# A change to a kernel

A Trainium2 kernel in raw Bass. Each change is traced through the code before it is run; then its result is given, and at the end why.

## The inputs

From the reference program:

~~~python
kernel_name = 'mk_recurrent_d1_jaxref_r4_6749d9'
~~~

The reference program's inputs, by name, type and shape:

~~~text
L0_attn_x: float32 [8, 512, 512]
L0_attn_Wq: float32 [512, 512]
L0_attn_bq: float32 [512]
L0_attn_Wk: float32 [512, 512]
L0_attn_bk: float32 [512]
L0_attn_Wv: float32 [512, 512]
L0_attn_bv: float32 [512]
L0_attn_Wo: float32 [512, 512]
L0_attn_bo: float32 [512]
L0_ffn_SU_ug: float32 [512]
L0_ffn_SU_dp: float32 [2048]
L0_ffn_Wscale_ug: float32 [4096]
L0_ffn_Wscale_dp: float32 [512]
L0_ffn_W_up: float32 [2048, 512]
L0_ffn_W_gate: float32 [2048, 512]
L0_ffn_W_down: float32 [512, 2048]
~~~

## The kernel

This version passes the check below. Parts that the changes do not touch are left out, as marked.

~~~python
from contextlib import ExitStack
import concourse.bass as bass
from concourse import mybir
F32 = mybir.dt.float32
F16 = mybir.dt.float16
BF16 = mybir.dt.bfloat16
I32 = mybir.dt.int32
ALU = mybir.AluOpType
ACT = mybir.ActivationFunctionType
AX_X = mybir.AxisListType.X
REDUCE_MAX = bass.bass_isa.ReduceOp.max
P = 128
CHUNKS, T, D = 8, 512, 512
F = 2048
HEAD_DIM = D // 16
KB = D // P
TB = T // P
NI = F // P
EPS = 1e-5
PAIRS = CHUNKS // 2
FP = NI // 2
QKV_GROUPS = 6
GROUPS = QKV_GROUPS + 2 * FP
LOADS = GROUPS + 2 * (KB + 1)
RING = (1, 2, 3, 4, 0)
X_SCALE = 256.0
TOP, TOP_SUM = 14, 12
TINY, TINY_ROOT = 27, 77
TINY_SQUARE = 2.0 ** -100
EXPONENT = 0x7F800000
ROOT_BITS = 127 << 22
INVERSE_ROOT_BITS, NEWTON_STEPS = 0x5F3759DF, 3
MARGIN = 1.02
BK, BV, BQ, SU_UG, SU_DP, WS_GATE, WS_UP, BO, WS_DOWN = 0, 4, 8, 12, 16, 32, 48, 64, 68
VECS = 72
K, V, Q, O = range(4)
IS_GATE, IS_UP = 3, 4
GATE, UP = 0, 1
HI, LO = 0, 1
B11, B21, B22, T1, T2, T3, T4 = range(7)
B12 = T1
PLAIN_B = ((B11, B12), (B21, B22))
S1, S2, S3, S4, A11, A12, A22 = range(7)
P1, P6, P7, P4, P5, P3, P2 = range(7)
FACTORS = ((A11, B11), (S2, T2), (S3, T3), (A22, T4), (S1, T1), (S4, B22), (A12, B21))
CHAIN_BANKS, LEFT_BANKS, RIGHT_BANKS = (0, 1), (2, 3), (4, 5)
FIRST_BLOCKS = ((0, B11), (0, B21), (1, B11), (1, B21), (0, B12), (0, B22), (1, B12), (1, B22))
FIRST_CHUNKS = (0, 1)
X_BANKS = {(0, B11): 4, (0, B21): 5, (1, B11): 6, (1, B21): 7, (0, B12): 1, (0, B22): 3, (1, B12): 4, (1, B22): 5}
FIRST_ORDER = (0, 2, 1, 3)
ROW_OF, CHUNK_OF = (0, 1, 1, 0), (0, 1, 0, 1)
TILE_OF = tuple(2 * r + c for r, c in zip(ROW_OF, CHUNK_OF))
C11, C22, C21, C12 = range(4)
PLAIN_BANKS = (0, 1, 2, 3)
FOLD_BANK, DOWN_FOLD_BANK, NORM_BANK = (4, 5), (6, 7), 7
D_BANK = (7, 0, 1, 2)
R_BANK = (3, 4, 5, 6)
QUADS = (0, 2, 1, 3)
DOWN_FROM, DOWN_EVERY = 20, 16
SCALE_DOWN_AT, FOLD_DOWN_AT, TAKE_DOWN_AT = 4, (7, 9, 11, 13), (9, 11, 13, 14)
DOWN_HIGH_AT, DOWN_LOW_AT = 14, 15
S_TILES = (27, 43, 59, 72, 76, 80, 84)
S_EARLY = len(S_TILES)
S_RING = S_EARLY + 5
S_LATE_FROM = 5
STATS_AT = (16, 18)
FLY_AT = {6: ((0, 0),), 7: ((0, 1), (1, 0), (1, 1))}
FOLD_HIGH_AT, FOLD_LOW_AT = {(12, 0): 0, (13, 1): 0}, {(12, 0): 0, (15, 1): 0}
for _i in range(1, FP):
    if _i >= 2:
        FLY_AT[8 * _i + 8], FLY_AT[8 * _i + 9] = ((_i, 0),), ((_i, 1),)
    FOLD_HIGH_AT[8 * _i + 11, 0], FOLD_HIGH_AT[8 * _i + 15, 1] = _i, _i
    FOLD_LOW_AT[8 * _i + 13, 0], FOLD_LOW_AT[8 * _i + 16, 1] = _i, _i
FOLD_AT, TAKE_FOLD_AT, UG_LOW_AT = {18: 0, 19: 1}, {19: 0, 20: 1}, {20: 0, 21: 1}
for _q in range(2, 4 * FP):
    FOLD_AT[2 * _q + 16], TAKE_FOLD_AT[2 * _q + 17], UG_LOW_AT[2 * _q + 18] = _q, _q, _q
SQUARE_AT = (3, 3, 4, 4, 5, 5, 6, 7)
NORM_AT = (6, 7, 8, 8, 9, 10, 10, 11)
EARLY_STORES = (3, 5)
def kind_of(g):
    return g % 3 if g < QKV_GROUPS else IS_GATE + (g - QKV_GROUPS) % 2
ON_ACT = (K, Q, IS_GATE)
def tiles_before(p, g):
    return 4 * (p * sum(kind_of(j) in ON_ACT for j in range(GROUPS)) + sum(kind_of(j) in ON_ACT for j in range(g)))
def nth(p, g):
    return GROUPS * (p - 1) + g
def group_order(g):
    if g == 0:
        return [(0, P1), (0, P2), (0, P6), (0, P5), (0, P7), (1, P1)]
    head = [(g - 1, P4), (g, P6), (g - 1, P3), (g, P2), (g, P7)]
    if g < GROUPS - 1:
        return head + [(g + 1, P1), (g, P5)]
    return head + [(g, P5), (g, P4), (g, P3)]
ORDER = [at for g in range(GROUPS) for at in group_order(g)]
def products_to(p, g, m):
    return len(ORDER) * (p - 1) + ORDER.index((g, m)) + 1
def down_of(n):
    e, at = divmod(n - DOWN_FROM, DOWN_EVERY)
# ... lines 99 to 106 left out
def build(nc, x, x_t, wk_t, wv_t, wq_t, wo_t, ug_t, down_t, vecs, ident_in, hada_in, signs_in, out):
    scr_g = nc.dram_tensor("scr_g", (GROUPS, P, 4096), F16, kind="Internal").ap()
    scr_f = nc.dram_tensor("scr_f", (2 * FP, P, 1024), F32, kind="Internal").ap()
    scr_d = nc.dram_tensor("scr_d", (KB, P, KB, 1024), F16, kind="Internal").ap()
    scr_m = nc.dram_tensor("scr_m", (2, 2 * TB, P), F32, kind="Internal").ap()
    scr_o = nc.dram_tensor("scr_o", (P, 4096), F16, kind="Internal").ap()
    with ExitStack() as ctx_stack:
        def sb(name, shape, dt=F32):
            return ctx_stack.enter_context(nc.sbuf_tensor(name, shape, dt))
        def sem(name):
            return ctx_stack.enter_context(nc.semaphore(name))
        h_all = sb("h_all", [P, FP * 2048])
        raw_ug = h_all[:, :].rearrange("p (i m k n) -> p i m k n", i=FP, m=2, k=KB)
        h_late = h_all[:, 2048 * (FP - 2):].bitcast(F16)
        h = h_all[:, :].bitcast(F16).rearrange("p (i t s n) -> p i t s n", i=FP, t=4, s=2)
        ring = sb("ring", [P, 5, 4096], F16)
        xops = sb("xops", [P, 2, 2, 7, 512], F16)
        work = sb("work", [P, 14, 512])
        x_ln, t_sums = work[:, 0:8, :], work[:, 8:12, :]
        spread = work[:, 8:12, :].rearrange("p (m c) n -> p m c n", m=2)
        ctx = sb("ctx", [P, 9, 512])
        x_res = sb("x_res", [P, TB, 512])
        gate_g = sb("gate_g", [P, 2, 512])
        s_f = sb("s_f", [P, 2, 512])
        gates = sb("gates", [P, TB, 512])
        ident, hada = sb("ident", [P, P]), sb("hada", [P, P])
        signs = sb("signs", [P, P], F16)
        vec = sb("vec", [P, VECS])
        raw_attn = [ctx[:, 0:4, :], ctx[:, 5:9, :], x_res[:, :, :]]
        raw_o = x_res[:, :, :]
        fly = x_res[:, :, :].rearrange("p a n -> p (a n)").rearrange("p (m a b n) -> p m a b n", m=2, a=2, b=2)
        down_squares = x_res[:, 0:2, :].bitcast(BF16).rearrange("p a n -> p (a n)").rearrange("p (r n) -> p r n", r=KB)
        def attn_unkept():
            return ring[:, 4, 0:2048].bitcast(BF16)
        def squares(i):
            return (s_f, gate_g, gates[:, 0:2, :], gates[:, 2:4, :])[i % 4].rearrange("p a n -> p (a n)").bitcast(BF16)
        def stats_in(t):
            return (s_f if t < 2 else gate_g)[:, t % 2, :]
        def stage(q):
            return (s_f if q % 4 < 2 else gate_g)[:, q % 2, :]
        amax = sb("amax", [P, 12])
        amax_all = sb("amax_all", [P, 12])
        M_SU, M_GATE, M_UP, M_COEF, M_DOWN = 4, 5, 6, 7, 8
        norms = sb("norms", [P, 2 * NI])
        minus_half = sb("minus_half", [P, 2 * TB])
        ones = sb("ones", [P, 1], BF16)
        pw = sb("pw", [P, NI])
        s_attn, i_attn = sb("s_attn", [P, 4]), sb("i_attn", [P, 4])
        bv_in = sb("bv_in", [P, KB])
        s_ugw, i_ugw = sb("s_ugw", [P, 4]), sb("i_ugw", [P, 4])
        s_ug, s_w, i_ug, i_w = s_ugw[:, 0:2], s_ugw[:, 2:4], i_ugw[:, 0:2], i_ugw[:, 2:4]
        su_out = sb("su_out", [P, 2, KB])
        su2, bound = sb("su2", [P, 1]), sb("bound", [P, NI])
        s_h, i_h = sb("s_h", [P, NI]), sb("i_h", [P, NI])
        gate_out, up_out = sb("gate_out", [P, NI]), sb("up_out", [P, NI])
        coef_down = sb("coef_down", [P, NI])
        coef_e = sb("coef_e", [P, NI])
        s_d, i_d, d_out = sb("s_d", [P, KB]), sb("i_d", [P, KB]), sb("d_out", [P, KB])
        stats = sb("stats", [P, 2 * TB, 6])
        mean_var = sb("mean_var", [P, 2 * TB, 2])
        var_eps, rstd = sb("var_eps", [P, 2 * TB]), sb("rstd", [P, 2 * TB])
        newton = sb("newton", [P, 2 * TB])
        mean_root = sb("mean_root", [P, 2, 2 * TB])
        ctx_max, ctx_max_all = sb("ctx_max", [P, 9]), sb("ctx_max_all", [P, 1])
        s_c, i_c = sb("s_c", [P, 1]), sb("i_c", [P, 1])
        o_in, o_out = sb("o_in", [P, 1]), sb("o_out", [P, 1])
        bank = [ctx_stack.enter_context(nc.psum_tensor(f"bank{i}", [P, 512], F32)) for i in range(8)]
        ident_loaded, vec_loaded, hada_loaded = sem("ident_loaded"), sem("vec_loaded"), sem("hada_loaded")
        x_first_loaded = [sem(f"x_first_loaded{t}") for t in range(2 * TB)]
        x_t_loaded = [sem(f"x_t_loaded{c}") for c in range(2)]
        stats_loaded, stats_taken = sem("stats_loaded"), sem("stats_taken")
        mean_root_made, mean_root_stored, spread_loaded = sem("mean_root_made"), sem("mean_root_stored"), sem("spread_loaded")
        attn_raw_loaded = [sem(f"attn_raw_loaded{m}") for m in range(4)]
        ug_loaded = [sem(f"ug_loaded{i}") for i in range(FP)]
        d_loaded = [sem(f"d_loaded{e}") for e in range(KB)]
        d_stored = [sem(f"d_stored{e}") for e in range(KB)]
        slot_loaded = [sem(f"slot_loaded{s}") for s in range(5)]
        piece_stored = [sem(f"piece_stored{s}") for s in range(3)]
        stage_stored = [sem(f"stage_stored{s}") for s in range(4)]
        s_loaded, s_stored = sem("s_loaded"), sem("s_stored")
        s_late_stored = [sem(f"s_late_stored{s}") for s in range(2)]
        o_stored = sem("o_stored")
        x_res_loaded = [sem(f"x_res_loaded{t}") for t in range(TB)]
        out_stored = [sem(f"out_stored{t}") for t in range(TB)]
        prep_step = sem("prep_step")
        halves_set, ones_set = sem("halves_set"), sem("ones_set")
        attn_squared, attn_bounded, attn_scaled = sem("attn_squared"), sem("attn_bounded"), sem("attn_scaled")
        squared, normed = sem("squared"), sem("normed")
        norms_read = sem("norms_read")
        max_ready, max_all_ready = sem("max_ready"), sem("max_all_ready")
        flown_hi, flown_split = sem("flown_hi"), sem("flown_split")
        coef_ready, su_ready, flown = sem("coef_ready"), sem("su_ready"), sem("flown")
        fold_done, stage_made = sem("fold_done"), sem("stage_made")
        attn_hi, ug_hi, piece_made = sem("attn_hi"), sem("ug_hi"), sem("piece_made")
        s_summed, s_hi, s_made = sem("s_summed"), sem("s_hi"), sem("s_made")
        d_squared, d_bounded, d_flown = sem("d_squared"), sem("d_bounded"), sem("d_flown")
        d_folded, d_scaled, d_hi, d_made = sem("d_folded"), sem("d_scaled"), sem("d_hi"), sem("d_made")
        o_max_ready, o_bounded, o_scaled = sem("o_max_ready"), sem("o_bounded"), sem("o_scaled")
        o_hi, o_made = sem("o_hi"), sem("o_made")
        var_ready, rstd_ready, xn_ready, xp_done = sem("var_ready"), sem("rstd_ready"), sem("xn_ready"), sem("xp_done")
        x_hi, t_made = sem("x_hi"), sem("t_made")
        x_made, x_half, x_ready = sem("x_made"), sem("x_half"), sem("x_ready")
        plain_done, product_done = sem("plain_done"), sem("product_done")
        copied, summed = sem("copied"), sem("summed")
        act_tiles, phi_made, kv_made, scanned = sem("act_tiles"), sem("phi_made"), sem("kv_made"), sem("scanned")
        ctx_made = sem("ctx_made")
        ctx_max_ready, ctx_max_all_ready, ctx_split = sem("ctx_max_ready"), sem("ctx_max_all_ready"), sem("ctx_split")
        h_made, h_hi, h_ready = sem("h_made"), sem("h_hi"), sem("h_ready")
        quad_done, o_done = sem("quad_done"), sem("o_done")
        gate_ready, o_read, out_ready = sem("gate_ready"), sem("o_read"), sem("out_ready")
        block = ctx_stack.enter_context(nc.Block())
        def half_slot(n):
            return ring[:, n // 2, 2048 * (n % 2):2048 * (n % 2) + 2048]
        def first_piece(n):
            return half_slot(n % 3).rearrange("p (s k r n) -> p s k r n", s=2, k=KB, r=2)
        def sum_part(n, a):
            if n < S_RING:
                return half_slot(3 + a)
            at = 3 if a == 2 and n % 2 else a
            return h_late[:, 2048 * at:2048 * at + 2048]
        def s_raw(n):
            return sum_part(n, 0).bitcast(F32).rearrange("p (k r n) -> p k r n", k=KB, r=2)
        def s_sum(n):
            return sum_part(n, 1).bitcast(F32).rearrange("p (o k n) -> p o k n", o=4, k=2)
        def s_out(n):
            return sum_part(n, 2).rearrange("p (s m) -> p s m", s=2)
        def weight_of(slot, s, b, kk):
            if b < A11:
                return ring[:, slot, 2048:4096].rearrange("p (s o k n) -> p s o k n", s=2, o=4, k=2)[:, s, b, kk, :]
            plain = ring[:, slot, 0:2048].rearrange("p (s k r n) -> p s k r n", s=2, k=KB, r=2)
            return plain[:, s, kk + (0 if b == A11 else 2), 1 if b == A22 else 0, :]
        def quad(slot):
            return ring[:, slot, :].rearrange("p (e k s n) -> p e k s n", e=KB, k=KB, s=2)
        def o_weight(slot):
            return ring[:, slot, :].rearrange("p (k s n) -> p k s n", k=KB, s=2)
        def raw_down(e):
            return ring[:, 3 + e % 2, :].bitcast(F32).rearrange("p (k n) -> p k n", k=NI)
        def free_tokens(b0, b1, dt):
            return xops[:, :, :, b0:b1, :].rearrange("p a s b n -> p (a s) (b n)").bitcast(dt)
        fly_down = free_tokens(T3, T4 + 1, F32).rearrange("p r (k n) -> p r k n", k=KB)
        fly_first = free_tokens(T3, T4 + 1, F32).rearrange("p (m a) (b n) -> p m a b n", m=2, b=2)
        flown_high = free_tokens(T2, T3, F16)
        def flown_low(i, m):
# ... lines 250 to 264 left out
        def plain_bank(g, j):
            return bank[PLAIN_BANKS[(4 * g + j) % len(PLAIN_BANKS)]]
        def chain_bank(g):
            return bank[CHAIN_BANKS[g % 2]]
        def left_bank(g):
            return bank[LEFT_BANKS[g % 2]]
        def right_bank(g):
            return bank[RIGHT_BANKS[g % 2]]
        def wait_taken(eng, p, g, j):
# ... lines 274 to 276 left out
            elif kind == V:
# ... lines 278 to 280 left out
        def wait_free(eng, p, g, j):
# ... lines 282 to 288 left out
            elif kind in (V, Q):
                eng.wait_ge(ctx_made, 8 * p + 4 * ((g - 3) // 3) + j + 1)
            elif kind == IS_GATE:
# ... lines 292 to 304 left out
        def _(sp):
            def store_stage(q):
# ... lines 307 to 309 left out
                sp.dma_start(dst, stage(q)).then_inc(stage_stored[q % 4], 16)
# ... lines 311 to 313 left out
            def load_down(e):
                if e == 1:
                    sp.wait_ge(attn_squared, 3)
                elif e >= 2:
                    sp.wait_ge(d_stored[e - 2], 16)
                sp.dma_start(raw_down(e), down_t[e, :, :, :]).then_inc(d_loaded[e], 16)
            def store_down(e):
                sp.wait_ge(d_made, e + 1)
                src = made_down(e).rearrange("p (q k) s n -> p q (k s n)", q=KB)
                sp.dma_start(scr_d[:, :, e, :].rearrange("q p n -> p q n"), src).then_inc(d_stored[e], 16)
            def load_first_quad(n):
# ... lines 325 to 327 left out
                elif n >= 2:
# ... lines 329 to 331 left out
            def wait_used(p, n):
# ... lines 333 to 335 left out
                elif q < KB:
                    sp.wait_ge(quad_done, KB * (2 * p + cc) + q + 1)
                else:
                    sp.wait_ge(o_done, TB * (2 * p + cc + 1))
            def load(p, n):
# ... lines 341 to 344 left out
                elif slot in (3, 4):
                    sp.wait_ge(quad_done, 7 + slot - 3)
                elif slot == 0:
                    sp.wait_ge(o_done, 2 * TB)
# ... lines 349 to 357 left out
                elif q < KB:
# ... lines 359 to 373 left out
            def load_res(c):
                for t in range(TB):
                    if c:
                        sp.wait_ge(out_stored[t], 16 * c)
                    else:
                        sp.wait_ge(o_made, 1)
                    sp.dma_start(x_res[:, t, :], x_t[c, :, t, :]).then_inc(x_res_loaded[t], 16)
            def store(c):
                for t in range(TB):
                    sp.wait_ge(out_ready, 4 * c + t + 1)
                    sp.dma_start(out[c, t * P:(t + 1) * P, :], x_res[:, t, :]).then_inc(out_stored[t], 16)
            for c in FIRST_CHUNKS:
                for t in range(TB):
                    sp.dma_start(x_ln[:, TB * c + t, :], x[c, t * P:(t + 1) * P, :]) \
                        .then_inc(x_first_loaded[TB * c + t], 16)
                if c == FIRST_CHUNKS[0]:
                    sp.dma_start(ident[:, :], ident_in).then_inc(ident_loaded, 16)
            for m, w in ((K, wk_t), (V, wv_t), (Q, wq_t)):
                sp.dma_start(raw_attn[m], w).then_inc(attn_raw_loaded[m], 16)
                if m == K:
                    sp.dma_start(vec[:, :], vecs).then_inc(vec_loaded, 16)
            sp.dma_start(hada[:, :], hada_in).then_inc(hada_loaded, 16)
            sp.dma_start(signs[:, :], signs_in).then_inc(hada_loaded, 16)
            for i in range(FP):
                sp.dma_start(raw_ug[:, i, :, :, :], ug_t[i, :, :, :, :]).then_inc(ug_loaded[i], 16)
                if i in EARLY_STORES:
                    store_piece(EARLY_STORES.index(i))
            load_down(0)
            load_down(1)
            for n in range(GROUPS):
                if n >= QKV_GROUPS:
                    store_stage(2 * (n - QKV_GROUPS))
                    store_stage(2 * (n - QKV_GROUPS) + 1)
                if n >= len(EARLY_STORES):
                    store_piece(n)
                if n in (10, 13, 17, 21):
                    e = (n - 9) // 4
                    store_down(e)
                    if e < 2:
                        load_down(e + 2)
                if n == GROUPS - 3:
                    sp.wait_ge(flown, FP)
                    sp.dma_start(raw_o, wo_t).then_inc(attn_raw_loaded[O], 16)
            load_first_quad(0)
            load_first_quad(1)
            load_x(1)
            load_first_quad(2)
            load_first_quad(3)
            sp.wait_ge(o_made, 1)
            sp.dma_start(scr_o, ring[:, 0, :]).then_inc(o_stored, 16)
            load_res(0)
            for n in range(KB, 2 * KB - 1):
                load_first_quad(n)
                if n == KB:
                    spread_stats(1)
            store(0)
            load_res(1)
            load_first_quad(2 * KB - 1)
            for p in range(1, PAIRS):
                for n in range(LOADS):
                    load(p, n)
                    if n == len(RING) - 1:
                        store(2 * p - 1)
                        load_res(2 * p)
                    if n == GROUPS + 4 and p < PAIRS - 1:
                        load_x(p + 1)
                        spread_stats(p + 1)
                store(2 * p)
                load_res(2 * p + 1)
            store(CHUNKS - 1)
            for t in range(TB):
                sp.wait_ge(out_stored[t], 16 * CHUNKS)
        @block.gpsimd
        def _(pool):
            pool.memset(minus_half[:, :], -0.5).then_inc(halves_set, 1)
            pool.wait_ge(halves_set, 1)
            def rstd_of(p):
# ... lines 451 to 454 left out
            def load_stats(p, c):
                if c:
                    pool.wait_ge(stats_taken, 2 * p - 1)
                elif p == 1:
                    pool.wait_ge(piece_made, GROUPS)
                    for s in range(4):
                        pool.wait_ge(stage_stored[s], 16 * FP)
                else:
                    pool.wait_ge(out_ready, 8 * p - 8)
# ... lines 464 to 469 left out
            def down_bound(e):
                pool.wait_ge(d_squared, e + 1)
                all_max(M_DOWN + e, M_DOWN + e + 1).then_inc(d_bounded, 1)
            def load_blocks(n):
                if n == S_RING:
                    pool.wait_ge(quad_done, 2 * KB)
                elif n:
# ... lines 477 to 482 left out
                else:
                    for q in (2 * (n - QKV_GROUPS), 2 * (n - QKV_GROUPS) + 1):
                        pool.wait_ge(stage_stored[q % 4], 16 * (q // 4 + 1))
# ... lines 486 to 523 left out
        def _(act):
# ... lines 525 to 530 left out
            def first_x_high(a):
                kk, b = FIRST_BLOCKS[a]
                act.wait_ge(xp_done, a + 1)
                src = bank[X_BANKS[kk, b]]
# ... lines 535 to 550 left out
            def attn_high(n):
# ... lines 552 to 554 left out
                act.activation(first_piece(n)[:, HI, :, :, :], attn_rows(raw_attn[m], n // 3), ACT.Copy,
                               scale=s_attn[:, m:m + 1]).then_inc(attn_hi, 1)
# ... lines 557 to 562 left out
            def ug_high(n, second):
                q, k0 = 2 * (n - QKV_GROUPS) + second, 0 if second else 2
                act.wait_ge(fold_done, q + 1)
                if q < 4:
                    act.wait_ge(normed, FP)
                else:
                    act.wait_ge(stage_stored[q % 4], 16 * (q // 4))
# ... lines 570 to 572 left out
                for k in range(2):
                    at, m = slice(256 * k, 256 * k + 256), (n - QKV_GROUPS) % 2
                    last = act.activation(stage(q)[:, at], bank[FOLD_BANK[q % 2]][:, at], ACT.Copy,
                                          scale=su_out[:, m, k0 + k:k0 + k + 1])
# ... lines 577 to 581 left out
            def fold_high(i, m):
# ... lines 583 to 586 left out
                act.activation(flown_high[:, 2 * m:2 * m + 2, :],
                               raw_ug[:, i, m, :, :].rearrange("p (r k) n -> p r (k n)", r=2), ACT.Copy,
                               scale=s_w[:, m:m + 1]).then_inc(flown_hi, 1)
            def s_high(n):
# ... lines 591 to 593 left out
                elif 0 < n < S_RING:
                    act.wait_ge(s_stored, 16 * n)
                src = s_sum(n).rearrange("p o k n -> p (o k n)")
                if n < QKV_GROUPS:
                    last = act.activation(s_out(n)[:, HI, :], src, ACT.Copy, scale=s_attn[:, n % 3:n % 3 + 1])
# ... lines 599 to 601 left out
            def square_down(e):
                act.wait_ge(d_loaded[e], 16)
                act.wait_ge(flown, 2 * e + 2)
                if e:
                    act.wait_ge(d_squared, e)
                else:
                    act.wait_ge(piece_made, QKV_GROUPS)
                act.activation(down_squares, raw_down(e).rearrange("p (r k) n -> p r (k n)", r=KB), ACT.Square,
                               accum_out=amax[:, M_DOWN + e:M_DOWN + e + 1]).then_inc(d_squared, 1)
# ... lines 611 to 617 left out
            def o_high():
# ... lines 619 to 622 left out
                act.activation(o_weight(0)[:, :, HI, :], raw_o, ACT.Copy, scale=s_attn[:, O:O + 1]).then_inc(o_hi, 1)
# ... lines 624 to 628 left out
            def take_k_or_q(p, g, j):
# ... lines 630 to 636 left out
                act.activation(exp_tile(n), src, ACT.Exp, bias=vec[:, b + f:b + f + 1], scale=i_attn[:, m:m + 1])
                if p == 0 or j == C21:
                    wait_free(act, p, g, j)
                act.activation(tile(g, j), src, ACT.Relu, bias=vec[:, b + f:b + f + 1], scale=i_attn[:, m:m + 1]) \
                    .then_inc(act_tiles, 1)
            def take_gate(p, g, j):
# ... lines 643 to 648 left out
                act.activation(tile(g, j), src, ACT.Silu, scale=gate_out[:, at:at + 1]).then_inc(act_tiles, 1)
# ... lines 650 to 655 left out
            def take(p, g, j):
# ... lines 657 to 659 left out
                elif kind == IS_GATE:
                    take_gate(p, g, j)
                elif kind == IS_UP:
# ... lines 663 to 666 left out
            def first_group(g):
                for j in range(4):
# ... lines 669 to 675 left out
                    for i in range(FP):
# ... lines 677 to 682 left out
                    if (4 * g + j, 1) in FOLD_HIGH_AT:
                        fold_high(FOLD_HIGH_AT[4 * g + j, 1], 1)
                    if after[1] == 0:
                        square_down(after[0])
                    if at == DOWN_HIGH_AT:
                        down_high(e)
                    if 4 * g + j - 1 in S_TILES:
                        s_high(S_TILES.index(4 * g + j - 1))
            def group(p, g):
                if g == 0:
                    copy_sum(p, g, 0)
                elif kind_of(g - 1) != IS_UP:
                    take(p, g - 1, C22)
                copy_sum(p, g, 1)
                if g and kind_of(g - 1) == IS_UP:
                    take(p, g - 1, C22)
                if g:
                    take(p, g - 1, C21)
                copy_sum(p, g, 2)
                if g + 1 < GROUPS:
                    copy_sum(p, g + 1, 0)
                if p == 1 and late_sums(g - 1) is not None:
                    s_high(late_sums(g - 1))
                if g:
                    take(p, g - 1, C12)
                take(p, g, C11)
            def silu_outs(c):
                for t in range(TB):
                    if t == 0:
                        act.wait_ge(quad_done, KB * c + KB)
                    if c:
                        act.wait_ge(out_ready, 4 * c - 4 + t + 1)
                    act.activation(gates[:, t, :], bank[D_BANK[t]][:, :], ACT.Silu, scale=d_out[:, t:t + 1]) \
                        .then_inc(gate_ready, 1)
            square_attn(K)
            first_x_high(0)
            first_x_high(1)
            attn_high(0)
            for a in range(2, 8):
                first_x_high(a)
            square_attn(V)
            square_attn(Q)
            attn_high(1)
            act.wait_ge(vec_loaded, 16)
            for g in range(GROUPS):
                first_group(g)
            late_high(4 * GROUPS - 2)
            late_high(4 * GROUPS - 1)
            s_high(S_EARLY)
            o_high()
            s_high(S_EARLY + 1)
            silu_outs(0)
            s_high(S_EARLY + 2)
            x_high(1, 0)
            t_high(1, 0)
            s_high(S_EARLY + 3)
            x_high(1, 1)
            t_high(1, 1)
            s_high(S_EARLY + 4)
            silu_outs(1)
            for p in range(1, PAIRS):
                for g in range(GROUPS):
                    group(p, g)
                for j in (C22, C21, C12):
                    take(p, GROUPS - 1, j)
                silu_outs(2 * p)
                if p < PAIRS - 1:
                    x_high(p + 1, 0)
                    t_high(p + 1, 0)
                    x_high(p + 1, 1)
                    t_high(p + 1, 1)
                silu_outs(2 * p + 1)
        @block.vector
        def _(dve):
            class Chain:
                def __init__(self, counter):
                    self.counter, self.n = counter, 0
                def after(self, ins):
                    self.n += 1
                    ins.then_inc(self.counter, 1)
                    dve.wait_ge(self.counter, self.n)
            prep = Chain(prep_step)
            def pow2(src, factor, scale, inverse, top=TOP, least=TINY):
                t = pw[:, 0:src.free_size()]
                prep.after(dve.tensor_scalar(t, src, factor, None, ALU.mult))
                prep.after(dve.tensor_scalar(t.bitcast(I32), t.bitcast(I32), EXPONENT, None, ALU.bitwise_and))
                prep.after(dve.tensor_scalar(inverse.bitcast(I32), t.bitcast(I32), float(least << 23),
                                             -float(top << 23), ALU.max, ALU.add))
                prep.after(dve.tensor_scalar(scale.bitcast(I32), inverse.bitcast(I32), -1.0,
                                             float(254 << 23), ALU.mult, ALU.add))
            def root_scale(src, scale, inverse, top, least):
                t = pw[:, 0:src.free_size()]
                prep.after(dve.tensor_scalar(t, src, MARGIN * MARGIN, None, ALU.mult))
                prep.after(dve.tensor_scalar(t.bitcast(I32), t.bitcast(I32), 1, EXPONENT,
                                             ALU.logical_shift_right, ALU.bitwise_and))
                prep.after(dve.tensor_scalar(inverse.bitcast(I32), t.bitcast(I32), float((least - 64) << 23),
                                             float((64 - top) << 23), ALU.max, ALU.add))
                prep.after(dve.tensor_scalar(scale.bitcast(I32), inverse.bitcast(I32), -1.0,
                                             float(254 << 23), ALU.mult, ALU.add))
            def root(t):
                prep.after(dve.tensor_scalar(t.bitcast(I32), t.bitcast(I32), 1, None, ALU.logical_shift_right))
                prep.after(dve.tensor_scalar(t.bitcast(I32), t.bitcast(I32), float(ROOT_BITS), None, ALU.add))
            def absmax(dst, src):
                return dve.tensor_reduce(dst, src, AX_X, ALU.max, apply_absolute_value=True)
            def first_stats():
                for t in [TB * c + t for c in FIRST_CHUNKS for t in range(TB)]:
# ... lines 789 to 792 left out
            def chunk_stats(p, c):
# ... lines 794 to 796 left out
                last.then_inc(stats_taken, 1)
                if c:
                    dve.wait_ge(stats_taken, 2 * p)
                    variances(p)
            def variances(p):
# ... lines 802 to 804 left out
                last = dve.tensor_scalar(var_eps[:, :], mean_var[:, :, 1], EPS, None, ALU.add)
# ... lines 806 to 809 left out
            def first_inverse_root():
                prep.after(dve.tensor_scalar(newton[:, :].bitcast(I32), var_eps[:, :].bitcast(I32), 1, None,
                                             ALU.logical_shift_right))
                prep.after(dve.tensor_scalar(rstd[:, :].bitcast(I32), newton[:, :].bitcast(I32), -1.0,
                                             float(INVERSE_ROOT_BITS), ALU.mult, ALU.add))
                for _ in range(NEWTON_STEPS):
                    prep.after(dve.scalar_tensor_tensor(newton[:, :], rstd[:, :], -0.5, rstd[:, :], ALU.mult, ALU.mult))
                    prep.after(dve.tensor_tensor(newton[:, :], newton[:, :], var_eps[:, :], ALU.mult))
                    prep.after(dve.scalar_tensor_tensor(rstd[:, :], newton[:, :], 1.5, rstd[:, :], ALU.add, ALU.mult))
# ... lines 819 to 838 left out
            def first_x_low(a):
                kk, b = FIRST_BLOCKS[a]
                src = bank[X_BANKS[kk, b]]
# ... lines 842 to 845 left out
                elif a % 4 == 3:
# ... lines 847 to 871 left out
            def add(p, g, j):
# ... lines 873 to 875 left out
                dve.tensor_tensor(tile(g, j), at[:, :], tile(g, j), ALU.add).then_inc(summed, 1)
            def feature(p, g, j):
                n = 16 * p + 8 * (g // 3) + (4 if g % 3 == Q else 0) + j
                dve.wait_ge(act_tiles, tiles_before(p, g) + j + 1)
                dve.scalar_tensor_tensor(tile(g, j), exp_tile(n), 1.0, tile(g, j), ALU.min, ALU.add) \
                    .then_inc(phi_made, 1)
            def times_v(p, g, j):
# ... lines 883 to 888 left out
                dve.scalar_tensor_tensor(tile(g, j), src, bv_in[:, f:f + 1], tile(g - 1, j), ALU.add, ALU.mult) \
                    .then_inc(kv_made, 1)
            def scan(p, g, j):
                dve.wait_ge(kv_made, 8 * p + 4 * (g // 3) + j + 1)
                dve.tensor_tensor_scan(tile(g, j), tile(g, j), tile(g, j), 0.0, ALU.add, ALU.bypass) \
                    .then_inc(scanned, 1)
            def context(p, g, j):
                fp = g // 3
                if p:
                    dve.wait_ge(o_done, 2 * TB * p)
# ... lines 899 to 917 left out
            def use(p, g, j):
# ... lines 919 to 921 left out
                elif kind == V:
                    times_v(p, g, j)
                    scan(p, g, j)
                elif kind == Q:
                    feature(p, g, j)
                    context(p, g, j)
                elif kind == IS_UP:
# ... lines 929 to 935 left out
            def ctx_scale(p):
                dve.wait_ge(ctx_max_all_ready, p + 1)
                pow2(ctx_max_all[:, 0:1], 1.0, s_c[:, :], i_c[:, :])
# ... lines 939 to 945 left out
            def weight_scale(m):
# ... lines 947 to 949 left out
                if m == V:
                    dve.wait_ge(vec_loaded, 16)
                    prep.after(dve.tensor_scalar(bv_in[:, :], vec[:, BV:BV + KB], s_attn[:, V:V + 1], X_SCALE,
# ... lines 953 to 967 left out
            def s_sums(n):
# ... lines 969 to 977 left out
                prep.after(dve.tensor_tensor(to[:, S1, :, :], a21, a22, ALU.add))
# ... lines 979 to 991 left out
            def read_norms():
                dve.wait_ge(normed, FP)
                dve.tensor_scalar(norms[:, :], bank[NORM_BANK][:, 0:2 * NI], MARGIN, TINY_SQUARE,
# ... lines 995 to 998 left out
                prep.after(absmax(amax[:, M_SU:M_SU + 1], vec[:, SU_UG:SU_UG + KB]))
                dve.tensor_reduce(amax[:, M_GATE:M_UP + 1], norms[:, :].rearrange("p (m i) -> p m i", m=2),
                                  AX_X, ALU.max).then_inc(max_ready, 1)
            def scale_gate_up():
# ... lines 1003 to 1007 left out
                for m in range(2):
                    last = dve.tensor_scalar(su_out[:, m, :], vec[:, SU_UG:SU_UG + KB], s_ug[:, m:m + 1],
                                             i_w[:, m:m + 1], ALU.mult, ALU.mult)
                last.then_inc(su_ready, 1)
            def scale_hidden():
                prep.after(dve.tensor_tensor(su2[:, :], amax_all[:, M_SU:M_SU + 1], amax_all[:, M_SU:M_SU + 1],
                                             ALU.mult))
                prep.after(dve.tensor_tensor(bound[:, :], vec[:, WS_GATE:WS_GATE + NI], vec[:, WS_UP:WS_UP + NI],
# ... lines 1016 to 1020 left out
                for m, dst, w in ((GATE, gate_out, WS_GATE), (UP, up_out, WS_UP)):
                    prep.after(dve.tensor_scalar(dst[:, :], vec[:, w:w + NI], i_ug[:, m:m + 1],
                                                 D ** -0.5 / X_SCALE, ALU.mult, ALU.mult))
                prep.after(dve.tensor_tensor(up_out[:, :], up_out[:, :], s_h[:, :], ALU.mult))
                prep.after(dve.tensor_tensor(coef_down[:, :], vec[:, SU_DP:SU_DP + NI], i_h[:, :], ALU.mult))
                absmax(amax[:, M_COEF:M_COEF + 1], coef_down[:, :]).then_inc(max_ready, 1)
                dve.sem_inc(coef_ready, 1)
            def fly_rows(i, level):
                raw = raw_ug[:, i, :, :, :].rearrange("p m (a b) n -> p m a b n", a=2)
                mid = fly if i >= 2 else fly_first
                if level == 0:
# ... lines 1032 to 1034 left out
                    if i >= 2:
                        dve.wait_ge(piece_made, QKV_GROUPS)
                        dve.wait_ge(d_squared, i // 2)
# ... lines 1038 to 1042 left out
                dve.tensor_tensor(to_low, low, high, ALU.add)
# ... lines 1044 to 1054 left out
            def fly_down_level(e, level):
                raw, mid = raw_down(e).rearrange("p (r k) n -> p r k n", r=KB), fly_down
                src, dst = (mid, raw) if level % 2 else (raw, mid)
                if level == 0:
                    dve.wait_ge(d_squared, e + 1)
# ... lines 1060 to 1069 left out
                dve.tensor_tensor(to_low, low, high, ALU.add)
# ... lines 1071 to 1075 left out
            def scale_down(e):
# ... lines 1077 to 1084 left out
                                             d_norm, ALU.mult))
                pow2(pw[:, 4:5], (F * P) ** 0.5, s_d[:, at], i_d[:, at])
                prep.after(dve.tensor_scalar(coef_e[:, :], coef_down[:, :], s_d[:, at], None, ALU.mult))
                prep.after(dve.tensor_scalar(d_out[:, at], i_d[:, at], vec[:, WS_DOWN + e:WS_DOWN + e + 1],
                                             F ** -0.5, ALU.mult, ALU.mult))
            def take_down(e, j):
                dve.wait_ge(d_folded, 4 * e + j + 1)
                src = bank[DOWN_FOLD_BANK[j % 2]][:, :].rearrange("p (k n) -> p k n", k=KB)
                dve.tensor_tensor(fly_down[:, j, :, :], src,
                                  coef_e[:, KB * j:KB * j + KB].unsqueeze(2).to_broadcast([P, KB, P]),
                                  ALU.mult).then_inc(d_scaled, 1)
            def down_low(e):
                for a in range(2):
                    ks = slice(8 * a, 8 * a + 8)
                    dve.wait_ge(d_hi, 2 * e + a + 1)
                    dve.wait_ge(d_scaled, 4 * e + 2 * a + 2)
                    at = made_down(e)[:, ks, :, :].rearrange("p (r k) s n -> p r k s n", r=2)
                    last = dve.tensor_tensor(at[:, :, :, LO, :], fly_down[:, 2 * a:2 * a + 2, :, :],
                                             at[:, :, :, HI, :], ALU.subtract)
                last.then_inc(d_made, 1)
            def o_absmax():
                dve.wait_ge(attn_raw_loaded[O], 16)
                absmax(amax[:, O:O + 1], raw_o.rearrange("p a n -> p (a n)")).then_inc(o_max_ready, 1)
            def o_scale():
                dve.wait_ge(o_bounded, 1)
                pow2(amax_all[:, O:O + 1], 1.0, s_attn[:, O:O + 1], i_attn[:, O:O + 1])
                prep.after(dve.tensor_scalar(o_in[:, :], i_attn[:, O:O + 1], i_attn[:, V:V + 1], HEAD_DIM ** -0.5,
                                             ALU.mult, ALU.mult))
                dve.sem_inc(o_scaled, 1)
            def o_low():
                at = o_weight(0)
                dve.wait_ge(o_hi, 1)
                dve.scalar_tensor_tensor(at[:, :, LO, :], raw_o, s_attn[:, O:O + 1], at[:, :, HI, :],
                                         ALU.mult, ALU.subtract).then_inc(o_made, 1)
            def out_scale():
                prep.after(dve.tensor_scalar(o_out[:, :], i_c[:, :], o_in[:, 0:1], None, ALU.mult))
            def biased(c, t):
                dve.wait_ge(gate_ready, 4 * c + t + 1)
                dve.wait_ge(x_res_loaded[t], 16 * (c + 1))
                dve.scalar_tensor_tensor(x_res[:, t, :], gates[:, t, :], vec[:, BO + t:BO + t + 1], x_res[:, t, :],
                                         ALU.mult, ALU.add)
            def gated(c, t):
                dve.wait_ge(o_done, 4 * c + t + 1)
                dve.scalar_tensor_tensor(s_f[:, t % 2, :], bank[R_BANK[t]][:, :], o_out[:, 0:1], gates[:, t, :],
                                         ALU.mult, ALU.mult).then_inc(o_read, 1)
                dve.wait_ge(o_read, 4 * c + t + 1)
                dve.tensor_tensor(x_res[:, t, :], x_res[:, t, :], s_f[:, t % 2, :], ALU.add).then_inc(out_ready, 1)
            def outputs(c):
                if c == 0:
                    for s in range(4):
                        dve.wait_ge(stage_stored[s], 16 * FP)
                for t in range(TB):
                    biased(c, t)
                for t in range(TB):
                    gated(c, t)
            def first_weights(g, part):
                if g < 4 and part == (3, 1, 1, 1)[g]:
                    attn_low(g + 2)
                if g == 2 and part == 1:
                    read_norms()
                elif g == 2 and part == 3:
                    scale_gate_up()
                for i, level in FLY_AT.get(4 * g + part, ()):
                    fly_rows(i, level)
                for m in range(2):
                    if (4 * g + part, m) in FOLD_LOW_AT:
                        fold_low(FOLD_LOW_AT[4 * g + part, m], m)
                if g == 4 and part == 2:
                    scale_hidden()
                if 4 * g + part in UG_LOW_AT:
                    ug_low(QKV_GROUPS + UG_LOW_AT[4 * g + part] // 2, UG_LOW_AT[4 * g + part] % 2)
                e, at = down_of(4 * g + part)
                if e is not None:
                    if at < 4:
                        fly_down_level(e, at)
                    elif at == SCALE_DOWN_AT:
                        scale_down(e)
                    elif at in TAKE_DOWN_AT:
                        take_down(e, TAKE_DOWN_AT.index(at))
                    elif at == DOWN_LOW_AT:
                        down_low(e)
                if 4 * g + part in S_TILES:
                    s_sums(S_TILES.index(4 * g + part))
                elif 4 * g + part - 2 in S_TILES:
                    s_low(S_TILES.index(4 * g + part - 2))
            def first_group(g):
                for j in range(4):
                    use(0, g, j)
# ... lines 1173 to 1175 left out
            def group(p, g):
                if g:
# ... lines 1178 to 1181 left out
                    add(p, g - 1, C12)
                add(p, g, C11)
# ... lines 1184 to 1186 left out
                add(p, g, C22)
# ... lines 1188 to 1194 left out
                if p < PAIRS - 1:
                    if g in STATS_AT:
                        chunk_stats(p + 1, STATS_AT.index(g))
                    elif g == STATS_AT[1] + 1:
                        means_and_roots(p + 1)
            def last_sums(p):
# ... lines 1201 to 1205 left out
                add(p, g, C12)
# ... lines 1207 to 1279 left out
        def _(pe):
# ... lines 1281 to 1292 left out
            def norm(i):
# ... lines 1294 to 1297 left out
                for m in range(2):
                    for r in range(2):
                        at = m * NI + 8 * r + i
                        for k in range(KB):
                            mm = pe.matmul(bank[NORM_BANK][:, at:at + 1], at_squares[:, m, k, r, :], ones[:, :],
                                           start=(k == 0), stop=(k == KB - 1))
                mm.then_inc(normed, 1)
            def fold(n, second):
# ... lines 1306 to 1311 left out
                elif q >= 2:
                    pe.wait_ge(stage_made, q - 1)
                pe.matmul(bank[FOLD_BANK[q % 2]][:, :], signs[:, :], flown_high[:, 2 * m + k0 // 2, :],
                          start=True, stop=False)
                pe.matmul(bank[FOLD_BANK[q % 2]][:, :], signs[:, :], flown_low(i, m)[:, 256 * k0:256 * k0 + 512],
                          start=False, stop=True).then_inc(fold_done, 1)
            def fold_down(e, j):
# ... lines 1319 to 1322 left out
                elif j:
                    pe.wait_ge(norms_read, 1)
                pe.matmul(bank[DOWN_FOLD_BANK[j % 2]][:, :], hada[:, :],
                          raw_down(e)[:, KB * j:KB * j + KB, :].rearrange("p k n -> p (k n)"),
                          start=True, stop=True).then_inc(d_folded, 1)
            def first_group(g):
                pe.wait_ge(piece_made, g + 1)
                for j in range(4):
                    wait_plain_bank(g, j)
                    plain_tile(g, j)
                    for i in range(FP):
# ... lines 1334 to 1340 left out
            def wait_bank(p, g, m):
                if m == P1:
                    if g >= 2:
                        wait_taken(pe, p, g - 2, C21)
                    else:
                        pe.wait_ge(gate_ready, 8 * p - 4 + (2, 3)[g])
                elif m in (P6, P7, P4):
                    pe.wait_ge(copied, 3 * nth(p, g) + (P6, P7, P4).index(m) + 1)
                elif m == P5:
                    if g >= 2:
                        pe.wait_ge(summed, 3 * nth(p, g - 2) + 3)
                    elif g == 1:
                        pe.wait_ge(o_read, 8 * p - 4 + 1)
                    else:
                        pe.wait_ge(gate_ready, 8 * p - 4 + 4)
                elif m == P3:
                    pe.wait_ge(summed, 3 * nth(p, g) + 2)
                elif g >= 2:
                    pe.wait_ge(summed, 3 * nth(p, g - 2) + 1)
                else:
                    pe.wait_ge(o_read, 8 * p - 4 + (2, 3)[g])
# ... lines 1362 to 1398 left out
            def first_transposes(c, ks):
                for t in range(TB):
                    pe.wait_ge(xn_ready, TB * c + t + 1)
                    for k in ks:
                        dh, kk = divmod(k, 2)
                        mm = pe.transpose(bank[X_BANKS[kk, PLAIN_B[dh][c]]][:, t * P:(t + 1) * P],
# ... lines 1405 to 1435 left out
            def wait_down_bank(c, t):
                p, cc = divmod(c, 2)
                if cc:
                    pe.wait_ge(gate_ready, 4 * c - 4 + t + 1)
                elif p == 0:
# ... lines 1441 to 1444 left out
                elif t == 0:
                    pe.wait_ge(gate_ready, 4 * c - 3)
                elif t < 3:
# ... lines 1448 to 1450 left out
            def down_part(c, a, ts):
# ... lines 1452 to 1459 left out
                for b in range(KB):
# ... lines 1461 to 1465 left out
                    for t in ts:
                        if a == 0 and b == 0:
                            wait_down_bank(c, t)
                        for n, (s, ws) in enumerate(((HI, HI), (HI, LO), (LO, HI))):
                            mm = pe.matmul(bank[D_BANK[t]][:, :], w[:, t, ws, :], at[:, s, :],
# ... lines 1471 to 1477 left out
            def out_product(c, t):
# ... lines 1479 to 1481 left out
                if t == 0:
# ... lines 1483 to 1487 left out
                    if p == 0 and cc == 0:
                        wait_taken(pe, 0, GROUPS - 1, PLAIN_BANKS.index(R_BANK[0]))
                        pe.wait_ge(stage_made, 4 * FP)
                    elif cc == 0:
                        pe.wait_ge(summed, 3 * nth(p + 1, 0))
                if cc:
                    pe.wait_ge(o_read, 4 * c - 4 + t + 1)
                cols = slice(t * P, (t + 1) * P)
                n = 0
                for f in range(KB):
                    at = ctx_s(4 * (f % 2) + 2 * (f // 2) + cc)
                    for s, ws in ((HI, HI), (HI, LO), (LO, HI)):
                        mm = pe.matmul(bank[R_BANK[t]][:, :], o_weight(slot)[:, f, ws, cols], at[:, s, :],
                                       start=(n == 0), stop=(n == 3 * KB - 1))
                        n += 1
                mm.then_inc(o_done, 1)
# ... lines 1504 to 1520 left out
def kernel(**inputs):
# ... lines 1522 to 1530 left out
    def pairs_of(w):
        return w.reshape(2, FP, P, KB, P).transpose(1, 4, 3, 0, 2).reshape(FP, P, KB, 2 * P)
# ... lines 1533 to 1536 left out
    arrays = {
        "x": part("L0_attn_x"),
        "x_t": part("L0_attn_x").reshape(CHUNKS, T, KB, P).transpose(0, 3, 2, 1),
# ... lines 1540 to 1555 left out
    args.append(nc.dram_tensor("out", (CHUNKS, D, T), F32, kind="ExternalOutput").ap())
# ... lines 1557 to 1559 left out
~~~

## The check

Each version is built for the chip and then run in the instruction-level simulator with its race detector on. The run must end, and the outputs must be finite and agree with the reference within bounds. A version can fail by a data race, a semaphore race, a deadlock, NaN or inf, wrong values, a read of memory that it has not written, or a refusal by the build. The simulator fills memory that was never written with NaN and refuses most reads of bytes that still belong to an earlier tile.

## Change 1, to the kernel above

~~~diff
--- before.py
+++ after.py
@@ -56,10 +56,10 @@
 D_BANK = (7, 0, 1, 2)
 R_BANK = (3, 4, 5, 6)
 QUADS = (0, 2, 1, 3)
-DOWN_FROM, DOWN_EVERY = 20, 16
+DOWN_FROM, DOWN_EVERY = 28, 16
 SCALE_DOWN_AT, FOLD_DOWN_AT, TAKE_DOWN_AT = 4, (7, 9, 11, 13), (9, 11, 13, 14)
 DOWN_HIGH_AT, DOWN_LOW_AT = 14, 15
-S_TILES = (27, 43, 59, 72, 76, 80, 84)
+S_TILES = (35, 51, 67, 76, 80, 84, 88)
 S_EARLY = len(S_TILES)
 S_RING = S_EARLY + 5
 S_LATE_FROM = 5
@@ -406,14 +406,16 @@
                     store_stage(2 * (n - QKV_GROUPS) + 1)
                 if n >= len(EARLY_STORES):
                     store_piece(n)
-                if n in (10, 13, 17, 21):
-                    e = (n - 9) // 4
+                if n in (12, 15, 19):
+                    e = (n - 11) // 4
                     store_down(e)
                     if e < 2:
                         load_down(e + 2)
                 if n == GROUPS - 3:
                     sp.wait_ge(flown, FP)
+                    sp.wait_ge(d_squared, KB)
                     sp.dma_start(raw_o, wo_t).then_inc(attn_raw_loaded[O], 16)
+            store_down(KB - 1)
             load_first_quad(0)
             load_first_quad(1)
             load_x(1)
~~~

### Trace

1. The hunks, in order.
- `DOWN_FROM` goes from 20 to 28. This moves every tile at which `down_of` issues down-weight work: `raw_down(e)` in ring slots 3 and 4, `down_squares` in `x_res`, `fly_down`, banks 6 and 7, and d_squared, d_flown, d_folded, d_scaled, d_hi, d_made.
- `S_TILES` moves to (35, 51, 67, 76, 80, 84, 88). It places `s_sums`, `s_high` and `s_low`.
- SP runs `store_down` at n = 12, 15, 19 with e = (n-11)//4, giving 0, 1, 2. The load of `raw_o` gains `wait_ge(d_squared, KB)`. `store_down(KB - 1)` now follows the loop.

2. Sizes. F = 2048 gives NI = 16, FP = 8, GROUPS = 6 + 16 = 22. First-pass tile indices `4 * g + j` run from 0 to 87.

3. SP indices. n = 12 gives e = 0 and load 2; n = 15 gives e = 1 and load 3; n = 19 gives e = 2 and no load. `load_down(e)` for e >= 2 waits `d_stored[e - 2]`, incremented by the store issued just before it. e = 3 is stored after the loop, so all four e are covered once.

4. Down schedule. `divmod(n - 28, 16)` puts e = 0 at 28..43, e = 1 at 44..59, e = 2 at 60..75 and e = 3 at 76..91. The old base ended at 83. Does anything run 88..91? For e = 3, `FOLD_DOWN_AT` 13 falls at tile 89, the takes at 13 and 14 at 89 and 90, `DOWN_HIGH_AT` 14 at 90, and `DOWN_LOW_AT` 15 at 91.

5. ACT's main sequence is printed in full. `down_high(e)` is called under `if at == DOWN_HIGH_AT:` inside `first_group`, for j in range(4) and g up to 21. After the loop come two `late_high` calls, whose body is left out, then `s_high(S_EARLY)` and `o_high()`. No printed call covers tile 90. `down_low(3)` needs `wait_ge(d_hi, 2 * e + a + 1)`, that is 7 and 8, and it is the step that raises d_made to 4. SP's `store_down(3)` does `sp.wait_ge(d_made, 4)`, then every later quad load queues behind it. DVE's tail is left out, but ACT's missing half alone starves the wait.

6. S tiles. `s_sums` needs `4 * g + part` = 88, `s_high` needs `4 * g + j - 1` = 88 (tile 89), and `s_low` needs tile 90. None exists. ACT's tail starts at `s_high(S_EARLY)` = `s_high(7)`, so index 6 is never split on the printed ACT stream. The following counts of s_hi and s_made come up one short.

7. Is there an earlier stop? `fly_rows(i, 0)` for i >= 2 has `dve.wait_ge(d_squared, i // 2)`. `FLY_AT` places i = 2 at tile 8*2+8 = 24, so DVE waits there for d_squared >= 1. That increment comes from `square_down(0)` on ACT, when `after[1] == 0`. The line setting `after` is left out; if it looks one tile ahead, this is tile 27, where it was 19 before. Formerly the squaring preceded the tile-24 wait.

8. Can ACT reach tile 27 while DVE stands at 24? Group 6 is a gate group drained by ACT, and piece 6 is finished by DVE at `UG_LOW_AT` 20 and 21, so PE and ACT can advance some way. `FOLD_HIGH_AT` puts (2, 0) at 8*2+11 = 27. That call belongs before the m = 1 test, hence before `square_down`, and reads `raw_ug[:, 2]` after flying. Its wait is left out. If it waits for `flown` >= 3, which only the blocked DVE supplies, there is a cycle. This is likely but rests on unseen lines.

9. The new `wait_ge(d_squared, KB)` at n = 19: SP has already stored piece 19 there. `square_down(3)` would be reached around tile 75, in group 18, and needs `d_loaded[3]`, issued at n = 15. The wait guards `down_squares` in `x_res[:, 0:2]` from `raw_o`, so it closes the overwrite without its own cycle.

10. Race check. `raw_down` keeps slots 3 and 4, while early S parts use `half_slot(3..5)`, within slots 1 and 2. No new overlap appears there.

11. Ranking. The truncation at tile 88 is certain: the e = 3 split and S index 6 have no issuer on ACT, so SP waits for d_made = 4 for ever. The d_squared/flown cycle at tiles 24 to 27 probably stops the run sooner, and it too is a hang. The forecast is a deadlock.

Verdict before the run: it deadlocks (chance of passing: 4 in 100).

### Result

The version deadlocked.

~~~text
DeadlockException: Deadlock detected!
simulate(): machine quiescent with 5 timeline(s) still parked — deadlock:
  Core 0: PL waits for DVE, DVE waits for PL.
  Core 0: PL is stuck at I-652 (EventSemaphore, just before kernel.py:488): s_summed (Sem184) is 6 and must be >= 7. DVE I-3850 (TensorTensor, kernel.py:983) would add 1, but comes 4 instructions after I-3844, where DVE is stuck; 14 more instructions would add to it.
  Core 0: DVE is stuck at I-3844 (EventSemaphore, just before kernel.py:980): s_loaded (Sem150) is 400 and must be >= 416. PL I-653 (DMACopy, kernel.py:488) would add 16, but comes 1 instruction after I-652, where PL is stuck; 14 more instructions would add to it.
  Core 0: SP is stuck at I-200 (DMACopy, kernel.py:323): d_made (Sem193) is 3 and must be >= 4. Everything found on this core that adds to it has run; DVE I-3705 (TensorTensor, kernel.py:1104) is the last in program order.
  Core 0: PE is stuck at I-7559 (EventSemaphore, just before kernel.py:1472): slot_loaded3 (Sem141) is 0 and must be >= 16. SP I-205 (DMACopy, kernel.py:331) would add 16, but comes 3 instructions after I-200, where SP is stuck; 22 more instructions would add to it.
  Core 0: ACT is stuck at I-1495 (EventSemaphore, just before kernel.py:602): s_summed (Sem184) is 6 and must be >= 8. DVE I-3850 (TensorTensor, kernel.py:983) would add 1, but comes 4 instructions after I-3844, where DVE is stuck; 14 more instructions would add to it.
~~~

## Trying a fix

Steps 4 to 6 found this: tiles end at 87, so `DOWN_LOW_AT` of e = 3 at 91 leaves d_made at 3 of 4, and S index 6 at 88 leaves s_summed at 6. Base 24 ends the split at 87; every S tile moves four back too.

~~~diff
--- before.py
+++ after.py
@@ -57,8 +57,8 @@
 R_BANK = (3, 4, 5, 6)
 QUADS = (0, 2, 1, 3)
-DOWN_FROM, DOWN_EVERY = 28, 16
+DOWN_FROM, DOWN_EVERY = 24, 16
 SCALE_DOWN_AT, FOLD_DOWN_AT, TAKE_DOWN_AT = 4, (7, 9, 11, 13), (9, 11, 13, 14)
 DOWN_HIGH_AT, DOWN_LOW_AT = 14, 15
-S_TILES = (35, 51, 67, 76, 80, 84, 88)
+S_TILES = (31, 47, 63, 72, 76, 80, 84)
 S_EARLY = len(S_TILES)
 S_RING = S_EARLY + 5
~~~

Down work now ends at tile 87 and the last `s_low` at 86, so no count is cut short. Stores at n = 12, 15, 19 still suit the new tiles, and the first squaring likely precedes the wait of `fly_rows(2, 0)` at 24. The order between down and S work stays that of the failing version. The risk is the four-tile shift against the eight-tile fly and fold schedule, whose left-out waits may matter; a pass is likely. Chance of passing: 86 in 100.

The patched version passed the check.

The run confirms that tile 87 as the last one suffices for both tables (the patched version was not run on a chip). It is a cure: the missing work is issued and no wait was dropped. It gives up half of the eight-tile shift of the down work and of the first three S tiles, and the whole four-tile shift of the last four S tiles. The two lines were not tested apart. The forecast's placing of the squaring is a guess at left-out lines.

## Why change 1 failed

The rule is that each wait for a value that its semaphore has not reached needs the increments up to that value to be issued. It comes from the code and the message. The Trainium skill's "Debugging Trainium Hangs" lists unsatisfiable semaphore waits as a cause of hangs, so a chip would hang too (not run).

Before the change the tables kept it by their values alone: base 20 ended the down work at tile 83, and the last S tile, 84, had its low half at 86.

The trace in hindsight. The deadlock forecast was right, and steps 4 to 6 decided it.

Step 11 is false where it says the "d_squared/flown cycle at tiles 24 to 27 probably stops the run sooner". With d_made at 3 and s_summed at 6, DVE had passed tile 24 and work through tile 84 was issued. Step 8's "This is likely" falls with it; it rested on the left-out wait in `fold_high` and on the unprinted line that sets `after`.

Step 6 saw the missing S index but did not trace it to the Pool and DVE cycle that the message puts first. By the message, DVE had gone on past the missing index and waited for `s_loaded` 416, while Pool held that load back until `s_summed` was 7.

To carry over. When a change shifts a table of tile indices that a fixed-length loop looks up, add each entry's largest follow-up offset and compare it with the loop's last index. Unless code after the loop issues it, work past the end is silently left out, and the waits of others for its semaphores stay.
